# A change to a kernel

A Trainium2 kernel in raw Bass. Each change is traced through the code before it is run; then its result is given, and at the end why.

## The inputs

From the reference program:

~~~python
kernel_name = 'mk_xattn_seq_d4_seqx_r4_e2b37e'
~~~

The reference program's inputs, by name, type and shape:

~~~text
x: float32 [2, 1024, 256]
ctx_1024: float32 [2, 77, 256]
itok_BxS_0_255: int32 [2, 1024]
mask_Bx1x1xS2_if1: int32 [2, 1, 1, 77]
L0_xattn_w_qkv: float32 [256, 768]
L0_xattn_b_qkv: float32 [768]
L0_xattn_w_ckv: float32 [256, 512]
L0_xattn_b_ckv: float32 [512]
L0_xattn_g1: float32 [256]
L0_xattn_be1: float32 [256]
L0_xattn_g2: float32 [256]
L0_xattn_be2: float32 [256]
L0_xattn_gf: float32 [256]
L0_xattn_bf: float32 [256]
L0_xattn_w1: float32 [256, 1024]
L0_xattn_b1: float32 [1024]
L0_xattn_w2: float32 [1024, 256]
L0_xattn_b2: float32 [256]
L1_xattn_Wq: float32 [3, 256, 256]
L1_xattn_bq: float32 [3, 256]
L1_xattn_Wk: float32 [3, 256, 256]
L1_xattn_bk: float32 [3, 256]
L1_xattn_Wv: float32 [3, 256, 256]
L1_xattn_bv: float32 [3, 256]
L1_xattn_gamma: float32 [3, 256]
L1_xattn_beta: float32 [3, 256]
L1_xattn_Wff: float32 [3, 256, 256]
L1_xattn_bff: float32 [3, 256]
L2_xattn_gamma_q: float32 [256]
L2_xattn_gamma_kv: float32 [256]
L2_xattn_Wq: float32 [256, 256]
L2_xattn_Wk: float32 [256, 256]
L2_xattn_Wv: float32 [256, 256]
L2_xattn_Wo: float32 [256, 256]
L3_xattn_wv: float32 [16, 16]
L3_xattn_wk: float32 [16, 16]
L3_xattn_wq: float32 [16, 16]
L3_xattn_w_out: float32 [256, 256]
L3_xattn_b_out: float32 [256]
L3_xattn_g1: float32 [256]
L3_xattn_beta1: float32 [256]
L3_xattn_w_ff1: float32 [256, 1024]
L3_xattn_b_ff1: float32 [1024]
L3_xattn_w_ff2: float32 [1024, 256]
L3_xattn_b_ff2: float32 [256]
L3_xattn_g2: float32 [256]
L3_xattn_beta2: float32 [256]
~~~

## The kernel

This version passes the check below. Parts that the changes do not touch are left out, as marked.

~~~python
from contextlib import ExitStack
import concourse.bass as bass
from concourse import mybir
F32 = mybir.dt.float32
F32R = mybir.dt.float32r
BF16 = mybir.dt.bfloat16
I32 = mybir.dt.int32
ALU = mybir.AluOpType
ACT = mybir.ActivationFunctionType
AX = mybir.AxisListType
ds = bass.ds
B, T, D, F, SC = 2, 1024, 256, 1024, 77
P = 128
TOK = B * T
NT = TOK // P
TB = T // P
CH = 512
# ... lines 18 to 24 left out
NCOLS = 60
MASKED = -1.0e37
NEG1 = -4294967296.0
NEG3_ROUND = -9.972771014849226e+19
LOWEST = -3.0e38
Q_RUNS = [(0, 3), (0, 2), (0, 1)]
# ... lines 31 to 37 stand in the diff
         self.out) = s
class NormSems:
    def __init__(self, s):
        self.step, self.var_ready, self.std_ready, self.scale_ready, self.normed, self.weighted, self.finished = s
class TurnSems:
    def __init__(self, s):
        self.turned, self.taken = s
class SquareSems:
    def __init__(self, s):
        self.product2, self.taken2 = s
class FeedForwardSems:
    def __init__(self, s):
        self.hid_product, self.hid_ready, self.hid_used, self.added = s
class KeyMaskSems:
    def __init__(self, s):
        self.row_ready, self.turned, self.row_cast, self.stored, self.spread = s
class ProjectSems:
    def __init__(self, s):
        self.product, self.evacuated, self.split, self.step, self.v_product, self.v_taken, self.v_ready = s[0:7]
        self.stored, self.v_stored, self.first_part = s[7:11], s[11:15], s[15]
# ... lines 58 to 67 stand in the diff
class ValueItem:
    def __init__(self, mms, p, row, g, dst):
        self.mms, self.p, self.row, self.g, self.dst = mms, p, row, g, dst
class KeyTile:
    def __init__(self, c, kind, j, diag, q0, first, last, index):
        self.c, self.kind, self.j, self.diag, self.q0 = c, kind, j, diag, q0
        self.first, self.last, self.index = first, last, index
class Attention:
# ... lines 76 to 84 stand in the diff
def build(nc, a, out):
    with ExitStack() as ctx:
        program(nc, ctx, a, out)
def program(nc, ctx, a, out):
    def sb(name, shape, dt=F32):
        return ctx.enter_context(nc.sbuf_tensor(name, shape, dt))
    def lasting(prefix, n):
        return [ctx.enter_context(nc.semaphore(f"{prefix}_{i}")) for i in range(n)]
    sets = [[ctx.enter_context(nc.semaphore(f"set{r}_{i}")) for i in range(SEMAPHORES)] for r in range(3)]
    taken = {}
    def sems(stage, kind, count):
        n = taken.get(stage, 0)
        taken[stage] = n + count
        assert taken[stage] <= SEMAPHORES
        return kind(sets[stage % 3][n:n + count])
# ... lines 100 to 102 left out
    Y = sb("y_tok", [P, NT * D])
# ... lines 104 to 132 left out
    MP = sb("neg_max_parts", [32, 3, 3, P], BF16)
    MPR = sb("neg_max_parts_r", [16, 3, 2, P], F32R)
# ... lines 135 to 144 left out
    PS = ctx.enter_context(nc.psum_tensor("banks", [P, 8, CH], F32))
# ... lines 146 to 149 left out
    PB = XT[:, :].rearrange("p (s r h n) -> p s r h n", s=2, r=2, h=2)
# ... lines 151 to 168 left out
    def need(e, sem, value):
        if not (isinstance(value, int) and value <= 0):
            e.wait_ge(sem, value)
# ... lines 172 to 179 left out
    def row(R, names, name):
        return R[:, names.index(name), :]
    ld = LoadSems(lasting("load", 11))
# ... lines 183 to 201 left out
    def load_block3(e):
# ... lines 203 to 205 left out
        e.wait_ge(ld.cleared, 1)
# ... lines 207 to 237 left out
    def ln(stage):
        return sems(stage, NormSems, 7)
# ... lines 240 to 243 left out
    def ln_vector(e, s, src, mode, eps, add=None, weighted=None):
        def statistics(c):
# ... lines 246 to 260 left out
            elif mode == "unbiased":
                e.tensor_scalar(VE[:, v], var, D / (D - 1.0), None, ALU.mult).then_inc(s.var_ready, 1)
            else:
                e.tensor_scalar(VE[:, v], var, eps, None, ALU.add).then_inc(s.var_ready, 1)
        def scales(c):
# ... lines 266 to 275 left out
            e.scalar_tensor_tensor(NB[:, v], MV[:, v, 0], -1.0, RS[:, v], ALU.mult, ALU.mult).then_inc(s.scale_ready, 1)
# ... lines 277 to 289 left out
    def ln_gpsimd(e, s, z, g, dst):
        for c in range(NC):
            e.wait_ge(s.normed, c + 1)
            e.tensor_tensor(four(dst, c), four(z, c), wide(g), ALU.mult).then_inc(s.weighted, 1)
    def ln_scalar(e, s, src, dst, mode, tn=None, cols=None):
# ... lines 295 to 307 left out
    def ctx_rms_vector(e, s, g, eps):
# ... lines 309 to 321 left out
        for b in range(B):
            e.scalar_tensor_tensor(CTXN[0:SC, b, :], CTXN[0:SC, b, :], RS[0:SC, b:b + 1], g[0:SC, :],
                                   ALU.mult, ALU.mult).then_inc(s.normed, 1)
# ... lines 325 to 327 left out
    def turn_chunk(e, s, c, src, ready=None):
# ... lines 329 to 344 left out
    def turn_tensor(e, s, src, ready=None):
# ... lines 346 to 350 left out
    def turn_square_tensor(e, tn, sq, w, src, ready=None):
# ... lines 352 to 359 left out
    def turn_ctx_tensor(e, s, src, ready=None, value=1):
# ... lines 361 to 375 left out
    VT = [SCR[:, :], OT[:, :], VS[:, 1, P:P + CH], VS[:, 1, P + CH:P + 2 * CH]]
    def part(parts, it, i, k):
# ... lines 378 to 388 left out
    def project_tensor(e, s, sections):
        for is_feature, it, i in in_order(sections):
# ... lines 391 to 395 left out
            else:
                need(e, s.v_taken, i - 3)
                for sl, mms in it.mms:
                    for j, (l, r) in enumerate(mms):
                        m = e.matmul(PS[0:it.p, 4 + i % 4, sl], l, r, start=(j == 0), stop=(j == len(mms) - 1))
                m.then_inc(s.v_product, 1)
    def project_scalar(e, s, sections, parts):
        for is_feature, it, i in in_order(sections):
# ... lines 404 to 406 left out
            need(e, s.split, i - 1)
            e.activation(RBUF[:, i % 2, 0:it.n], PS[:, i % 4, 0:it.n], it.func, bias=it.bias).then_inc(s.evacuated, 1)
            if i >= 4:
                e.wait_ge(s.stored[i % 4], 16 * (i // 4))
            e.activation(part(parts, it, i, 0), PS[:, i % 4, 0:it.n], it.func, bias=it.bias).then_inc(s.first_part, 1)
    def project_vector(e, s, sections, parts, relu):
# ... lines 413 to 418 left out
        vw = 32 if parts == 3 else 64
        hv = D // (16 if parts == 3 else 64)
        if parts == 3:
# ... lines 422 to 424 left out
        def value(v, i):
# ... lines 426 to 428 left out
            dst = VT[i % 4][0:v.p, 0:hv * vw].rearrange("p (h w) -> p h w", w=vw)[:, :, 0:D // hv]
            src = PS[0:v.p, 4 + i % 4, 0:D].rearrange("p (h w) -> p h w", h=hv)
            if v.row is None:
                e.tensor_copy(dst, src).then_inc(s.v_taken, 1)
            else:
                r = v.row[0:v.p, :].rearrange("p (h w) -> p h w", h=hv)
                e.tensor_tensor(dst, src, r, ALU.add).then_inc(s.v_taken, 1)
            if relu:
                e.wait_ge(s.v_taken, i + 1)
                e.tensor_scalar(dst, dst, 0.0, None, ALU.max).then_inc(s.v_ready, 1)
        for is_feature, it, i in in_order(sections):
# ... lines 440 to 444 left out
            p1 = part(parts, it, i, 0)
            if parts == 3:
                p2, p3 = (part(parts, it, i, k) for k in (1, 2))
                step(e.tensor_tensor(r, r, p1, ALU.subtract))
                step(e.tensor_copy(p2, r))
                e.tensor_tensor(p3, r, p2, ALU.subtract).then_inc(s.split, 1)
            else:
                e.tensor_tensor(part(parts, it, i, 1), r, p1.bitcast(F32), ALU.subtract).then_inc(s.split, 1)
    def project_sync(e, s, sections, parts, relu, A):
        def stored_after(feat, val):
            for u in range(4):
                need(e, s.stored[u], 16 * ((feat + 3 - u) // 4))
            for u in range(4):
                need(e, s.v_stored[u], 16 * ((val + 3 - u) // 4))
# ... lines 459 to 464 left out
        def load(k, upto):
            if pieces[k] == 0:
                stored_after(*loads[k][2:])
                if k == 0:
                    e.wait_ge(A.s.cleared, 1)
            while pieces[k] < upto:
                loads[k][1](e, A, pieces[k])
                pieces[k] += 1
        for number, (is_feature, it, i) in enumerate(in_order(sections)):
            if is_feature:
                e.wait_ge(s.split, i + 1)
                src = P3[:, i % 4] if parts == 3 else P2[i % 4].bitcast(F32)
                e.dma_start(it.dst, src[:, :, 0:it.n]).then_inc(s.stored[i % 4], 16)
                nf += 1
            else:
                e.wait_ge(s.v_ready if relu else s.v_taken, i + 1)
                e.dma_start(it.dst, VT[i % 4][0:it.p, 0:it.g * 128].rearrange("p (g w) -> p g w", g=it.g))\
                    .then_inc(s.v_stored[i % 4], 16)
                nv += 1
            for k, x in enumerate(loads):
                if number + 1 >= x[0] and pieces[k] < LOAD_PIECES:
                    load(k, pieces[k] + 1)
        for k in range(len(loads)):
            if pieces[k] < LOAD_PIECES:
                load(k, LOAD_PIECES)
        stored_after(nf, nv)
    def project(stage):
        return sems(stage, ProjectSems, 16)
    def q_items(b, w, off, dst, bias, func, diag=False):
        its = []
        for half in range(T // CH):
            c = b * (T // CH) + half
            for m in range(KT):
# ... lines 498 to 501 left out
                its.append(FeatureItem(
                    mms=mms, n=CH, func=func, bias=0.0 if bias is None else COL[:, bias + m:bias + m + 1],
                    reverse=dst is k3_dst, dst=dst(b, m)[:, :, half * CH:(half + 1) * CH]))
        return its
    def c_items(w, off, dst, bias, func, diag=False):
        its = []
        for m in range(KT):
# ... lines 509 to 512 left out
            its.append(FeatureItem(
                mms=mms, n=B * SC, func=func, bias=0.0 if bias is None else COL[:, bias + m:bias + m + 1],
                reverse=dst is c3_dst, dst=dst(m)))
# ... lines 516 to 522 left out
    def v_items(b, w, off, rowv, dst, ngroup, tile0):
        its = []
        for t in range(b * TB, (b + 1) * TB):
            mms = [(XTF[:, k, t * P:(t + 1) * P], w[:, k, off:off + D]) for k in range(KT)]
            its.append(ValueItem(mms=[(slice(0, D), mms)], p=P, row=rowv, g=ngroup,
                                       dst=dst[b, :, :, t % TB + tile0, :].rearrange("g p w -> p g w")))
        return its
    def vc_items(w, off, rowv, dst, ngroup, diag=False):
        its = []
        for b in range(B):
            lhs = [CTXT[:, k, b * SC:(b + 1) * SC] for k in range(KT)]
            if diag:
                mms = [(slice(k * P, (k + 1) * P), [(lhs[k], w)]) for k in range(KT)]
            else:
                mms = [(slice(0, D), [(lhs[k], w[:, k, off:off + D]) for k in range(KT)])]
# ... lines 538 to 550 stand in the diff
        A.loop = self_keys and not masked
        A.ahead = 1 if self_keys else 2
        A.pairs = A.nh // 2
        A.tiles = []
# ... lines 555 to 560 stand in the diff
                                               first=i == 0, last=i == len(keys) - 1, index=len(A.tiles)))
        A.nt = len(A.tiles)
        A.nt0 = sum(t.c == 0 for t in A.tiles)
        A.steps = A.nt * A.pairs
        A.chunks = []
        if ctx_keys and not window:
            n, size = A.nh * TB, 5 if self_keys else 6
            A.chunks += [("ctx", i, min(size, n - i), 0) for i in range(0, n, size)]
        if self_keys:
            A.chunks += [("self", h, i, half) for h in range(A.nh) for i in range(TB) for half in range(2)
                         if not causal or i * P >= half * CH]
# ... lines 572 to 580 stand in the diff
            A.loads = 4
        A.first_loads = (4 if dh == 16 else 7) * (not self_keys)
        A.constants_kept = constants_kept
        return A
    def order(A, r):
        def products(dg):
            return [("A", dg, i) for i in range(len(A.chunks))]
        m = [("M", 1, 0)] * (not A.window)
# ... lines 589 to 592 left out
        o = [[] for _ in range(A.nt + 1)]
        late = int(A.sums)
# ... lines 595 to 600 left out
        start = 3 if A.self and A.dh == 64 else 0
        span = A.nt + 1 if A.ahead == 2 else A.nt - 4 if A.dh == 16 else A.nt - 2
# ... lines 603 to 605 left out
        o[min(A.nt0 + 1, A.nt)].insert(0, ("C", 0, 0))
        o[min(A.nt0 + 2, A.nt)] += [(w, 0, 0) for w in A.outs]
# ... lines 608 to 610 left out
    def numbered(A, i, r):
        def count(k):
            return sum(x[0] != "C" for items in A.work[k + 1] for x in items)
        first = sum(count(k) for k in range(-1, r))
        turn = sum(count(k + 1) for k in range(A.turn)) if A.loop else 0
        assert turn % 2 == 0
        n, res = 0, []
        for items in A.work[r + 1]:
            row = []
            for w, dg, k in items:
                row.append((w, dg, k, i * turn + (first + n), 6 + (first + n) % 2))
# ... lines 622 to 624 left out
    def each_step(A, e, run):
        run(0, -1)
        run(0, 0)
        if A.loop:
            with e.Fori(0, (A.n - 2) // A.turn) as i:
                for r in range(A.turn):
                    run(i, r + 1)
        else:
            for r in range(1, A.n - 1):
                run(0, r)
        run(0, A.n - 1)
        run(0, A.n)
    def loaded_value(A, i, k):
        return (i + (k // A.slots + 1)) * (16 * A.loads) + 16 * A.first_loads * (slot_of(A, k) == 0)
    def slot_of(A, k):
        return k % A.slots
# ... lines 641 to 643 left out
    def slot16(A, u):
        if A.self:
            at = u * (2048 + 2 * (P + T))
            q, k = STK1[:, at:at + 2048], STK1[:, at + 2048:at + 2048 + 2 * (P + T)]
        else:
            q, k = STK1[:, (u + 1) * 2048:(u + 2) * 2048], STK1[:, 0:2048]
        return q.bitcast(BF16).rearrange("p (h n) -> p h n", h=4), \
            k.bitcast(BF16).rearrange("p (h n) -> p h n", h=4 if A.self else 32)
    def slot64(A, u):
        if A.self:
            return [STK1[:, u * 8192 + 2048 * i:u * 8192 + 2048 * (i + 1)].rearrange("p (h n) -> p h n", h=2)
                    for i in range(4)]
        q = [STK1[:, u * 4096 + 2048 * i:u * 4096 + 2048 * (i + 1)] for i in range(2)]
        return [x.rearrange("p (h n) -> p h n", h=2) for x in q] + \
            [STK1[:, 12288 + 1024 * i:12288 + 1024 * (i + 1)].rearrange("p (h n) -> p h n", h=8) for i in range(2)]
    def head_of_k(A, g, h):
        if A.self:
            return h
        return g * A.nh + h if A.dh == 64 else (4 * (g % 2) + h) * 2 * B + g // 2 % 2 * B + g // 4
    def slot_v(A, g, u):
        return V_SLOTS[u] if A.self else VS1[:, g * P:(g + 1) * P]
    def load_group(e, A, g, u, pieces=(0, 1, 2, 3)):
        sem = A.s.loaded[u]
        if A.dh == 16:
            q, k = slot16(A, u)
            row = 0
            for piece, ((q0, q1), (k0, k1)) in enumerate(zip(Q_RUNS, K_RUNS)):
                sl = slice(row, row + 16 * (q1 - q0))
                row = sl.stop
                if piece not in pieces:
                    continue
                def rows(parts, a, b):
                    return parts[g // 2, a:b, :, 4 * (g % 2):4 * (g % 2) + 4, :].rearrange("k d h n -> (k d) h n")
                context = C3[k0:k1, :, 4 * (g % 2):4 * (g % 2) + 4, g // 2 % 2, g // 4].rearrange("k d h n -> (k d) h n")
                e.dma_start(q[sl, :, :], rows(Q3, q0, q1)).then_inc(sem, 16)
                if A.self:
                    e.dma_start(k[sl, :, P:P + T], rows(K3, k0, k1)).then_inc(sem, 16)
                    e.dma_start(k[sl, :, 0:SC], context).then_inc(sem, 16)
            if A.self and 3 in pieces:
                v = V16.rearrange("b g p t w -> (b g p) (t w)")
                e.dma_start(V_SLOTS[u][:, 128:1152], v[g * P:(g + 1) * P, 128:1152]).then_inc(sem, 16)
                e.dma_start(V_SLOTS[u][0:SC, 0:128], v[g * P:g * P + SC, 0:128]).then_inc(sem, 16)
        else:
            qa, qb, ka, kb = (x.bitcast(F32) for x in slot64(A, u))
            def rows(parts, part):
                return parts[part, g * P:(g + 1) * P, :].rearrange("(h d) n -> d h n", h=2)
            loads = [(0, qa[0:64], rows(Q2, 0)), (1, qa[64:P], rows(Q2, 1)), (2, qb[0:64], rows(Q2, 0))]
            if A.self:
                loads += [(0, ka[0:64], rows(K2, 0)), (1, ka[64:P], rows(K2, 0)), (2, kb[0:64], rows(K2, 1)),
                          (3, VS[:, u, 0:1024], V64.rearrange("b g p t w -> (b g) p (t w)")[g])]
            for piece, dst, src in loads:
                if piece in pieces:
                    e.dma_start(dst, src).then_inc(A.s.loaded[u + 2] if A.self and piece >= 2 else sem, 16)
    def load_context(e, A, piece):
        sem = A.s.loaded[0]
        if piece == 3:
            V = V16 if A.dh == 16 else V64
            e.dma_start(VS1[0:SC, 0:A.n * P].rearrange("p (g w) -> p g w", g=A.n),
                        V.rearrange("b g p t w -> p (b g) t w")[0:SC, :, 0, :]).then_inc(sem, 16)
        elif A.dh == 16:
            k = slot16(A, 0)[1]
# ... lines 705 to 708 left out
        else:
            ka, kb = (x.bitcast(F32) for x in slot64(A, 0)[2:])
            dst, part = [(ka[0:64], 0), (ka[64:P], 0), (kb[0:64], 1)][piece]
            for b in range(B):
                e.dma_start(dst[:, 4 * b:4 * b + 4, 0:SC],
                            C2[part, :, b].rearrange("(h d) n -> d h n", d=64)).then_inc(sem, 16)
    LOAD_PIECES = 4
    def load_first(e, A, piece):
# ... lines 717 to 727 stand in the diff
    def clear_slots(e, A):
        s = A.s
        if A.ctx:
            for u in range(A.slots if A.self else 1):
                fill(e, V_SLOTS[u][:, 0:P] if A.self else VS1[:, 0:A.n * P], 0.0)
        for u in range(0 if A.constants_kept else A.slots):
            if A.dh == 16:
                if A.self or u == 0:
                    k = slot16(A, u)[1]
                    fill(e, k[:, :, 0:P], 0.0)
                    fill(e, k[K16:K16 + M_ROWS, :, 0:SC], 1.0)
                if A.self:
                    fill(e, k[K16:K16 + M_ROWS, :, P:P + T], 1.0)
            else:
                qa, qb, ka, kb = (x.bitcast(F32) for x in slot64(A, u))
                fill(e, qb[64:96, :, :], 0.0)
                if A.self or u == 0:
                    if A.ctx:
                        fill(e, ka[:, :, :], 0.0)
                        fill(e, kb[0:64, :, :], 0.0)
                    fill(e, kb[64:96, :, :], 0.0)
                    fill(e, kb[64:66, :, 0:T if A.self else SC], 1.0)
# ... lines 750 to 758 stand in the diff
                if t.first:
                    if r > 0:
                        e.wait_ge(s.denominated, 2 * r + t.c - 1)
                    e.tensor_scalar(total, p, 1.0, None, ALU.mult)
                else:
                    e.tensor_tensor(total, total, p, ALU.add)
# ... lines 765 to 794 stand in the diff
            need(e, s.chunk_free, n - 1)
            if w == "A":
                v = slot_of(A, r + dg)
                if k == 0:
                    e.wait_ge(s.loaded[v], loaded_value(A, i, r + dg))
                kind, h, qt, half = A.chunks[k]
                q, keys = slot16(A, v) if A.dh == 16 else slot64(A, v)[0::2]
                rows = K16 if A.dh == 16 else P
                if kind == "ctx":
                    wide = SC if A.dh == 16 else SC + 1
                    for j in range(qt):
                        hj, tj = divmod(h + j, TB)
                        add_mask = A.masked and A.dh == 16
                        o = PS[:, bank, j * 80:j * 80 + wide]
                        m = e.matmul(o, q[0:rows, hj, tj * P:(tj + 1) * P],
                                     keys[0:rows, head_of_k(A, r + dg, hj), 0:wide], start=True, stop=not add_mask, skip_group_check=True)
# ... lines 811 to 814 left out
                else:
                    wide = min(CH, (qt + 1) * P - half * CH) if A.causal else CH
                    diag = A.causal and qt // 4 == half
                    k0 = half * CH + (P if A.dh == 16 else 0)
                    m = e.matmul(PS[:, bank, 0:wide], q[0:rows, h, qt * P:(qt + 1) * P], keys[0:rows, h, k0:k0 + wide],
                                 start=True, stop=not diag, skip_group_check=True)
                    if diag:
                        m = e.matmul(PS[:, bank, wide - P:wide], IDB[:, :], CM_S[:, :], start=False, stop=True,
                                     skip_group_check=True)
            elif w == "M":
                e.wait_ge(s.max_ready, i * A.turn + (r + dg + 1))
                m = e.transpose(PS[0:A.nh * TB, bank, 0:P], MX[:, 0:A.nh * TB], ID[:, :])
            else:
                e.wait_ge(s.copied, (i * A.turn + (r + dg)) * 2 + (k + 1))
                rows = OT[:, :] if w == "E" else OD[:, :]
                p = P if w == "E" else 64
                for j in range(4):
                    m = e.transpose(PS[:, bank, j * p:(j + 1) * p], rows[:, j * P:(j + 1) * P], ID[0:p, 0:p])
            m.then_inc(s.chunk_ready, 1)
        def scores(t, pair, i, r):
            st = t.index * A.pairs + pair
            need(e, s.gated if A.window else s.p_ready, (i * A.turn + r) * A.steps + (st - 1))
            for hh in range(2):
                h, bank = 2 * pair + hh, 2 * (st % 2) + hh
                o = PS[:, bank, 0:CH - t.q0]
                qs = slice(t.c * CH + t.q0, (t.c + 1) * CH)
                if A.dh == 16:
                    q, k = slot16(A, slot_of(A, r))
                    rows = K16 + M_ROWS * (not A.window)
# ... lines 844 to 846 left out
                    if t.diag:
                        m = e.matmul(PS[:, bank, 0:P], IDB[:, :], CM_T[:, :], start=False, stop=True, skip_group_check=True)
                else:
                    qa, qb, ka, kb = slot64(A, slot_of(A, r))
# ... lines 851 to 855 left out
        def with_v(t, part, i, r):
            if part == 0:
                e.wait_ge(s.p_ready, (i * A.turn + r) * A.steps + (t.index + 1) * A.pairs)
                if t.first:
                    need(e, s.copied, (i * A.turn + r - 1) * 2 + (t.c + 1) if A.dh == 16 else (i * A.turn + r) * 2 + t.c)
            bank = 4 + t.c if A.dh == 16 else 4
            w = P // A.nh
            vt = t.j + (1 if t.kind == "self" and A.dh == 16 else 0)
            V = slot_v(A, r, slot_of(A, r))[:, vt * P:(vt + 1) * P].rearrange("p (h w) -> p h w", h=A.nh)
            for h in range(part * A.pairs, (part + 1) * A.pairs):
                m = e.matmul(PS[w * h:w * (h + 1), bank, t.q0:CH], V[:, h, :],
                             PB[:, t.index % 2, h // 2, h % 2, 0:CH - t.q0], start=t.first, stop=t.last,
                             skip_group_check=True)
                if A.dh == 64 and A.ctx:
                    m = e.matmul(PS[32 * h:32 * (h + 1), 5, :], ONESC[:, :], PB[:, t.index % 2, 0, h, :],
                                 start=t.first, stop=t.last, skip_group_check=True)
            if part == 1:
                m.then_inc(s.pv_tile, 1)
        def denominators(g, c):
            e.wait_ge(s.summed, 2 * g + c + 1)
            need(e, s.copied, 2 * g + c)
            for h in range(2):
                m = e.matmul(PS[32 * h:32 * (h + 1), 5, :], ONES[:, :], PSUMS[:, c, h, :], start=True, stop=True,
                             skip_group_check=True)
            m.then_inc(s.denominated, 1)
        def run(i, r):
            work = numbered(A, i, r)
            if A.window and 0 <= r < A.n:
                e.wait_ge(s.loaded[slot_of(A, r)], loaded_value(A, i, r))
            if r == A.n and A.sums:
                denominators(r - 1, 1)
            if r in (-1, A.n):
                for x in work[0]:
                    if x[0] != "C":
                        chunk(*x, i, r)
                return
# ... lines 892 to 898 stand in the diff
                pieces = []
                if idx < A.nt:
                    pieces += [(scores, A.tiles[idx], k) for k in range(A.pairs)]
                if idx > 0:
                    pieces += [(with_v, A.tiles[idx - 1], k) for k in range(2)]
                chunks = [x for x in work[idx] if x[0] != "C"]
                done = 0
                for k, (piece, t, part) in enumerate(pieces):
                    piece(t, part, i, r)
                    upto = (k + 1) * len(chunks) // len(pieces)
                    for x in chunks[done:upto]:
                        chunk(*x, i, r)
                    done = upto
        each_step(A, e, run)
    def attention_scalar(e, A):
        s = A.s
        def run(i, r):
            if r in (-1, A.n):
                return
            g = i * A.turn + r
            for t in A.tiles:
                for pair in range(A.pairs):
                    st = t.index * A.pairs + pair
                    e.wait_ge(s.gated if A.window else s.s_ready, g * A.steps + (st + 1))
                    need(e, s.pv_tile, g * A.nt + (t.index - 1))
                    if A.sums:
                        need(e, s.tile_summed, g * A.nt + (t.index - 1))
                    dst = PB[:, t.index % 2, pair, :, 0:CH - t.q0]
                    if A.window:
                        e.activation(dst, dst, ACT.Square, scale=A.scale).then_inc(s.p_ready, 1)
                    else:
                        bias = 0.0
                        if A.masked:
                            b = g // (A.n // B)
                            col = b if t.kind == "ctx" else b * TB + t.j
                            bias = KB[:, col:col + 1]
                        e.activation(dst, PS[:, 2 * (st % 2):2 * (st % 2) + 2, 0:CH - t.q0], ACT.Exp, scale=A.scale,
                                     bias=bias).then_inc(s.p_ready, 1)
        each_step(A, e, run)
    def attention_vector(e, A):
# ... lines 939 to 943 left out
        def gate(t, r, g):
            st = t.index * A.pairs + r
            e.wait_ge(s.s_ready, g * A.steps + (st + 1))
            need(e, s.pv_tile, g * A.nt + (t.index - 1))
            win = MB[:, ds(g // (A.n // B) * T + t.c * CH, CH)].unsqueeze(1).broadcast_to([P, 2, CH])
            e.scalar_tensor_tensor(PB[:, t.index % 2, r, :, :], PS[:, 2 * (st % 2):2 * (st % 2) + 2, :], 0.0, win,
                                   ALU.max, ALU.mult).then_inc(s.gated, 1)
        def part_of_max(i, n, bank, g):
            kind, h, qt, half = A.chunks[i]
            if A.masked and A.dh == 64:
                need(e, s.chunk_free, n - 1)
            scratch = (SCR[:, :], WA[:, 5248:5248 + CH])[i % 2]
            if kind == "ctx":
                src = PS[:, bank, 0:qt * 80].rearrange("p (j n) -> p j n", j=qt)[:, :, 0:SC]
                if A.masked and A.dh == 64:
                    m = MB[:, ds(g // (A.n // B) * SC, SC)].unsqueeze(1).broadcast_to([P, qt, SC])
                    tmp = scratch[:, 0:qt * SC].rearrange("p (j n) -> p j n", j=qt)
                    e.tensor_tensor(tmp, src, m, ALU.add)
                    e.drain()
                    src = tmp
                e.tensor_reduce(maxf[:, h:h + qt, 2], src, AX.X, ALU.max).then_inc(s.chunk_free, 1)
            elif A.masked:
                k0 = g // (A.n // B) * T + half * CH
                e.tensor_tensor_reduce(scratch, PS[:, bank, :], MB[:, k0:k0 + CH], 1.0, LOWEST, ALU.add, ALU.max,
                                       maxp[:, h, qt, half:half + 1]).then_inc(s.chunk_free, 1)
            else:
                wide = min(CH, (qt + 1) * P - half * CH)
                e.tensor_reduce(maxp[:, h, qt, half:half + 1], PS[:, bank, 0:wide], AX.X, ALU.max).then_inc(s.chunk_free, 1)
            if i == len(A.chunks) - 1:
                e.drain()
                e.tensor_reduce(MX[:, 0:A.nh * TB].rearrange("p (h t) -> p h t", h=A.nh), maxp, AX.X, ALU.max)\
                    .then_inc(s.max_ready, 1)
# ... lines 976 to 997 stand in the diff
                e.tensor_scalar(rc, den, 1e-6, None, ALU.max)
                e.drain()
                den = rc
            r = e.reciprocal(rc, den)
            if A.query_mask:
                t0 = g // (A.n // B) * TB + 4 * c
                e.drain()
                r = e.tensor_tensor(rc, rc, QM[:, t0:t0 + 4].unsqueeze(2).broadcast_to([P, 4, A.nh]), ALU.mult)
            return r
        def output(w, n, bank, g, c):
            if w == "D":
                den = PS[:, bank, 0:256].rearrange("p (j h w) -> p j h w", j=4, h=2)[:, :, :, 0]
                reciprocal(den, g, c).then_inc(s.chunk_free, 1)
                return
            o = PS[:, bank, :].rearrange("p (j h w) -> p j h w", j=4, h=A.nh)
            if A.dh == 16:
# ... lines 1014 to 1017 left out
            dst = Y[:, :].rearrange("p (b c j g w) -> p b c j g w", b=B, c=2, j=4, g=per)[
                :, ds(b, 1), c, :, ds(g % per, 1), :].rearrange("p o j q (h w) -> p (o j q) h w", h=A.nh)
            rc = RC[:, 0:4 * A.nh].rearrange("p (j h) -> p j h", j=4).unsqueeze(3).broadcast_to([P, 4, A.nh, A.dh])
            e.tensor_tensor(dst, o[:, :, :, 0:A.dh], rc, ALU.mult).then_inc(s.chunk_free, 1)
        def run(i, r):
            g = i * A.turn + r
            for idx, items in enumerate(numbered(A, i, r)):
                if A.window and r not in (-1, A.n) and idx < A.nt:
                    for pair in range(A.pairs):
                        gate(A.tiles[idx], pair, g)
                for w, dg, k, n, bank in items:
                    if w == "C":
                        last = A.nt0 if k == 0 else A.nt
                        e.wait_ge(s.pv_tile, (g + dg) * A.nt + last)
                        if A.sums:
                            e.wait_ge(s.denominated, 2 * (g + dg) + k + 1)
                        if A.dh == 64:
                            e.tensor_copy(OD[:, :], PS[0:64, 5, :])
                        e.tensor_copy(OT[:, :], PS[:, 4 + k if A.dh == 16 else 4, :]).then_inc(s.copied, 1)
                        continue
                    e.wait_ge(s.chunk_ready, n + 1)
                    if w == "A":
                        part_of_max(k, n, bank, g + dg)
                    elif w == "M":
                        split_max((r + dg) % 3, bank)
                    else:
                        output(w, n, bank, g + dg, k)
        each_step(A, e, run)
    HID = Y[:, :].rearrange("p (m n) -> p m n", m=F // P)
    MT_F = F // P
    def ffn_tensor(e, s, w1, w2):
        def hidden(i):
            c, m = divmod(i, MT_F)
            need(e, s.hid_ready, i - 3)
            for k in range(KT):
                mm = e.matmul(PS[:, i % 4, :], w1[:, k, m * P:(m + 1) * P], XTF[:, k, c * CH:(c + 1) * CH],
                              start=k == 0, stop=k == KT - 1)
            mm.then_inc(s.hid_product, 1)
        def second(i):
            c, m = divmod(i, MT_F)
            e.wait_ge(s.hid_ready, i + 1)
            if m == 0:
                need(e, s.added, 2 * (c - 1))
            for t in range(4):
                mm = e.matmul(PS[:, 4 + 2 * (c % 2) + t // 2, t % 2 * D:(t % 2 + 1) * D], HID[:, m, t * P:(t + 1) * P],
# ... lines 1063 to 1070 left out
    def ffn_scalar(e, s, func, col):
        for i in range(NC * MT_F):
            e.wait_ge(s.hid_product, i + 1)
            need(e, s.hid_used, i - 7)
            m = i % MT_F
            e.activation(HID[:, m, :], PS[:, i % 4, :], func, bias=COL[:, col + m:col + m + 1]).then_inc(s.hid_ready, 1)
# ... lines 1077 to 1079 left out
    def ffn_vector(e, s, b2):
        add_row(e, b2)
        for c in range(NC):
            e.wait_ge(s.hid_used, (c + 1) * MT_F)
            for k in range(2):
                x = X[:, 4 * c + 2 * k:4 * c + 2 * k + 2, :]
                e.tensor_tensor(x, x, PS[:, 4 + 2 * (c % 2) + k, :].rearrange("p (t d) -> p t d", t=2), ALU.add)\
                    .then_inc(s.added, 1)
    def square_tensor(e, s, w, pairs_of_tiles):
        for j in pairs_of_tiles:
            need(e, s.taken2, j - 3)
            for t in range(2):
                for k in range(KT):
                    tt = 2 * j + t
                    m = e.matmul(PS[:, j % 4, t * D:(t + 1) * D], XTF[:, k, tt * P:(tt + 1) * P], w[:, k, :],
                                 start=k == 0, stop=k == KT - 1, skip_group_check=True)
            m.then_inc(s.product2, 1)
    def square_vector(e, s, bias=None, leaky=None):
        if bias is not None:
            add_row(e, bias)
        for j in range(NT // 2):
            e.wait_ge(s.product2, j + 1)
            o = PS[:, j % 4, :].rearrange("p (t d) -> p t d", t=2)
# ... lines 1103 to 1105 left out
            else:
# ... lines 1107 to 1110 left out
                e.scalar_tensor_tensor(z, y, 0.2, y, ALU.mult, ALU.max)
                e.drain()
                e.tensor_tensor(x, x, z, ALU.add)
    def key_masks_vector(e, layer):
# ... lines 1115 to 1117 left out
        if layer == 0:
# ... lines 1119 to 1122 left out
            e.tensor_scalar(KB[0:SC, 0:B], KZ[0:SC, 0:B], NEG1, None, ALU.mult)
        else:
            e.tensor_scalar(KZ[:, :], KSUM[:, :], 0.0, None, ALU.is_equal)
            e.drain()
            e.tensor_scalar(KB[:, :], KZ[:, :], NEG1, None, ALU.mult)
    turn = lambda n: sems(n, TurnSems, 2)
    sq = lambda n: sems(n, SquareSems, 2)
    ff = lambda n: sems(n, FeedForwardSems, 4)
    mk = lambda n: sems(n, KeyMaskSems, 5)
    L = [6 + 4 * l for l in range(3)]
    at0 = attention(3, 16, 8, ctx_keys=True, self_keys=True, causal=True, scale=0.25)
# ... lines 1134 to 1136 left out
    at2 = attention(20, 16, 8, ctx_keys=True, window=True, scale=0.25)
    at3 = attention(24, 16, 8, ctx_keys=True, scale=0.0625, masked=True)
    p0, p1, p2, p3 = project(2), [project(l + 1) for l in L], project(19), project(23)
# ... lines 1140 to 1143 left out
    tn0, tn0c, tn0f = turn(1), turn(1), turn(4)
    tn1, tn1f, m1 = [turn(l) for l in L], [turn(l + 3) for l in L], [mk(l) for l in L]
    tn2, tn2c, tn2o = turn(18), turn(18), turn(21)
    tn3, tn3c, tn3o, tn3f = turn(22), turn(22), turn(25), turn(26)
# ... lines 1148 to 1169 left out
    r3 = lambda n: RA[:, ROWS_L3.index(n), :]
# ... lines 1171 to 1174 left out
    def _(e):
# ... lines 1176 to 1179 left out
        project_sync(e, p0, sections0, 3, False, at0)
        nxt()
        attention_sync(e, at0)
# ... lines 1183 to 1186 left out
        for l in range(3):
# ... lines 1188 to 1204 left out
            project_sync(e, p1[l], sections1[l], 2, True, at1[l])
# ... lines 1206 to 1214 left out
        project_sync(e, p2, sections2, 3, False, at2)
        nxt()
        attention_sync(e, at2)
# ... lines 1218 to 1222 left out
        project_sync(e, p3, sections3, 3, False, at3)
        nxt()
        attention_sync(e, at3)
# ... lines 1226 to 1233 left out
        e.wait_ge(ld.out, 16 * NC)
    @block.gpsimd
    def _(e):
        nxt = lambda: next_stage(e, "gpsimd")
        load_pool(e)
        nxt()
# ... lines 1240 to 1246 stand in the diff
        nxt()
        e.memset(WA[:, 4608:4992], 0.0).then_inc(ld.cleared, 1)
        for l in range(3):
            nxt()
            clear_slots(e, at1[l])
            nxt()
            attention_gpsimd(e, at1[l])
            nxt()
            ln_gpsimd(e, ln1[l], Y3, row(RB, ROWS_L1, f"gamma{l}"), X)
            nxt()
# ... lines 1257 to 1268 stand in the diff
        nxt()
        nxt()
        ln_gpsimd(e, ln3o, Y3, r3("g2"), X)
    @block.tensor
    def _(e):
# ... lines 1274 to 1280 left out
        attention_tensor(e, at0)
# ... lines 1282 to 1286 left out
        for l in range(3):
# ... lines 1288 to 1290 left out
            e.transpose(PS[0:n, 0, 0:p], KZ[0:p, 0:n], ID[0:p, 0:p]).then_inc(m1[l].turned, 1)
            nxt()
            project_tensor(e, p1[l], sections1[l])
# ... lines 1294 to 1301 left out
        project_tensor(e, p2, sections2)
        nxt()
        attention_tensor(e, at2)
# ... lines 1305 to 1310 left out
        project_tensor(e, p3, sections3)
        nxt()
        attention_tensor(e, at3)
# ... lines 1314 to 1321 left out
    def _(e):
# ... lines 1323 to 1329 left out
        attention_scalar(e, at0)
# ... lines 1331 to 1336 left out
        for l in range(3):
# ... lines 1338 to 1340 left out
            e.activation(KZB[0:n, 0:p], PS[0:n, 0, 0:p], ACT.Copy, scale=NEG1 * 8).then_inc(m1[l].row_cast, 1)
            nxt()
            project_scalar(e, p1[l], sections1[l], 2)
# ... lines 1344 to 1352 left out
        project_scalar(e, p2, sections2, 3)
        nxt()
        attention_scalar(e, at2)
# ... lines 1356 to 1361 left out
        project_scalar(e, p3, sections3, 3)
        nxt()
        attention_scalar(e, at3)
# ... lines 1365 to 1373 left out
    def _(e):
# ... lines 1375 to 1380 left out
        attention_vector(e, at0)
# ... lines 1382 to 1388 left out
        for l in range(3):
# ... lines 1390 to 1392 left out
            project_vector(e, p1[l], sections1[l], 2, True)
# ... lines 1394 to 1471 left out
~~~

## The check

Each version is built for the chip and then run in the instruction-level simulator with its race detector on. The run must end, and the outputs must be finite and agree with the reference within bounds. A version can fail by a data race, a semaphore race, a deadlock, NaN or inf, wrong values, a read of memory that it has not written, or a refusal by the build. The simulator fills memory that was never written with NaN and refuses most reads of bytes that still belong to an earlier tile.

## Change 1, to the kernel above

~~~diff
--- before.py
+++ after.py
@@ -31,7 +31,7 @@
 K_RUNS = [(0, 3), (1, 3), (2, 3)]
 K16 = 96
 M_ROWS = 3
-SEMAPHORES = 21
+SEMAPHORES = 23
 class LoadSems:
     def __init__(self, s):
         (self.x, self.w0, self.w1a, self.w1b, self.w1c, self.w2, self.w3, self.ctx, self.masks, self.cleared,
@@ -58,10 +58,9 @@
 class AttentionSems:
     def __init__(self, s):
         (self.s_ready, self.p_ready, self.gated, self.pv_tile, self.copied, self.chunk_ready, self.chunk_free,
-         self.max_ready, self.max_split, self.cleared, self.sending) = s[0:11]
-        self.loaded = s[11:18]
-        if len(s) > 18:
-            self.summed, self.denominated, self.tile_summed = s[18:21]
+         self.max_ready, self.max_split, self.cleared, self.summed, self.denominated, self.tile_summed) = s[0:13]
+        self.loaded = s[13:20]
+        self.rows_sent = s[20:23]
 class FeatureItem:
     def __init__(self, mms, n, func, bias, reverse, dst):
         self.mms, self.n, self.func, self.bias, self.reverse, self.dst = mms, n, func, bias, reverse, dst
@@ -76,9 +75,6 @@
     def __init__(self, dh, n, ctx, self_keys, causal, window, scale, masked, query_mask):
         self.dh, self.n, self.ctx, self.self, self.causal = dh, n, ctx, self_keys, causal
         self.window, self.scale, self.masked, self.query_mask = window, scale, masked, query_mask
-class MaxRows:
-    def __init__(self, sems):
-        self.total, self.sems = [0] * len(sems), sems
 class Weights:
     def __init__(self, qkv=None, ckv=None, w1=None, w2=None, out=None, bd=None):
         self.qkv, self.ckv, self.w1, self.w2, self.out, self.bd = qkv, ckv, w1, w2, out, bd
@@ -538,13 +534,12 @@
             its.append(ValueItem(mms=mms, p=SC, row=rowv, g=ngroup,
                                        dst=dst[b, :, 0:SC, 0, :].rearrange("g p w -> p g w")))
         return its
-    m_rows = MaxRows(lasting("max_rows_slot", 3))
     def attention(stage, dh, groups, ctx_keys=False, self_keys=False, causal=False, window=False, scale=1.0,
                   masked=False, query_mask=False, constants_kept=False):
         A = Attention(dh=dh, n=groups, ctx=ctx_keys, self_keys=self_keys, causal=causal, window=window, scale=scale,
                             masked=masked, query_mask=query_mask)
         A.sums = dh == 64 and self_keys
-        A.s = sems(stage, AttentionSems, 21)
+        A.s = sems(stage, AttentionSems, 23)
         A.nh = 4 if dh == 16 else 2
         A.slots = (3 if self_keys else 7) if dh == 16 else (2 if self_keys else 3)
         A.turn = 3
@@ -555,6 +550,7 @@
         for c in range(2):
             n_self = 0 if not self_keys else 4 * (c + 1) if causal else TB
             keys = [("ctx", 0)] * ctx_keys + [("self", j) for j in range(n_self)]
+            keys.sort(key=lambda x: (x[0] == "self") + (x[0] == "self" and not (causal and x[1] >= 4 * c)))
             for i, (kind, j) in enumerate(keys):
                 diag = causal and kind == "self" and j >= 4 * c
                 A.tiles.append(KeyTile(c=c, kind=kind, j=j, diag=diag, q0=P * (j - 4 * c) if diag else 0,
@@ -572,9 +568,6 @@
         A.outs = ("E",) if dh == 16 else ("D", "E")
         A.parts = 3 if dh == 16 else 2
         A.work = [order(A, r) for r in range(-1, A.n + 1)]
-        A.rows_before = list(m_rows.total)
-        for g in range(0 if window else groups):
-            m_rows.total[g % 3] += 16 * A.parts
         q_loads, kv_loads = (3, 4 * (ctx_keys + self_keys)) if dh == 16 else (3, 4)
         A.loads = q_loads + kv_loads * self_keys
         if dh == 64 and self_keys:
@@ -717,11 +710,34 @@
         load_group(e, A, 0, 0, (piece,))
     def attention_sync(e, A):
         s = A.s
-        for g in range(1, A.n):
-            if A.self and g == 2:
-                e.wait_ge(m_rows.sems[0], 16 * A.parts + A.rows_before[0])
-            need(e, s.pv_tile, (g - A.slots + 1) * A.nt)
-            load_group(e, A, g, slot_of(A, g))
+        def load(g):
+            if g < A.n:
+                need(e, s.pv_tile, (g - A.slots + 1) * A.nt)
+                load_group(e, A, g, slot_of(A, g))
+        def send_rows(g):
+            u = slot_of(A, g)
+            e.wait_ge(s.loaded[u], loaded_value(A, 0, g))
+            if A.self and A.dh == 64:
+                e.wait_ge(s.loaded[u + 2], (g // A.slots + 1) * 48)
+            e.wait_ge(s.max_split, g + 1)
+            for part in range(A.parts):
+                if A.dh == 16:
+                    dst, src = slot16(A, u)[0][K16 + part:K16 + part + 1], MP[0:32, g % 3, part, :]
+                else:
+                    dst, src = slot64(A, u)[1][64 + part:65 + part].bitcast(F32), MPR[0:16, g % 3, part, :].bitcast(F32)
+                e.dma_start(dst.rearrange("o h (t n) -> o (h t) n", n=P), src).then_inc(s.rows_sent[g % 3], 16)
+        first = 1 if A.self else 2
+        lead = A.slots - 1 if A.self else 3
+        for g in range(1, first + 1):
+            load(g)
+        if not A.window:
+            send_rows(0)
+        for g in range(first + 1, lead + 1):
+            load(g)
+        for g in range(A.n - 1):
+            if not A.window:
+                send_rows(g + 1)
+            load(g + lead + 1)
     def fill(e, where, value):
         e.memset(where, value)
         e.drain()
@@ -750,9 +766,7 @@
         e.drain().then_inc(s.cleared, 1)
     def attention_gpsimd(e, A):
         s = A.s
-        if A.window:
-            return
-        def sum_tiles(r):
+        for r in range(A.n if A.sums else 0):
             for t in A.tiles:
                 e.wait_ge(s.p_ready, r * A.steps + t.index + 1)
                 p, total = PB[:, t.index % 2, 0, :, :], PSUMS[:, t.c, :, :]
@@ -765,30 +779,6 @@
                 e.drain().then_inc(s.tile_summed, 1)
                 if t.last:
                     e.sem_inc(s.summed, 1)
-                if t.index == A.nt - 3:
-                    send(0, r)
-        def run(i, r):
-            if A.sums and 0 <= r < A.n:
-                sum_tiles(r)
-            elif r < A.n:
-                send(i, r)
-        def send(i, r):
-            k = r + 1
-            if k >= A.n:
-                return
-            u = slot_of(A, k)
-            e.wait_ge(s.loaded[u], loaded_value(A, i, k))
-            if A.self and A.dh == 64:
-                e.wait_ge(s.loaded[u + 2], (k // A.slots + 1) * 48)
-            e.wait_ge(s.max_split, i * A.turn + (k + 1))
-            e.sem_inc(s.sending, 1)
-            for part in range(A.parts):
-                if A.dh == 16:
-                    dst, src = slot16(A, u)[0][K16 + part:K16 + part + 1], MP[0:32, k % 3, part, :]
-                else:
-                    dst, src = slot64(A, u)[1][64 + part:65 + part].bitcast(F32), MPR[0:16, k % 3, part, :].bitcast(F32)
-                e.dma_start(dst.rearrange("o h (t n) -> o (h t) n", n=P), src).then_inc(m_rows.sems[k % 3], 16)
-        each_step(A, e, run)
     def attention_tensor(e, A):
         s = A.s
         def chunk(w, dg, k, n, bank, i, r):
@@ -892,7 +882,7 @@
             if A.self and A.dh == 64:
                 e.wait_ge(s.loaded[slot_of(A, r) + 2], (r // A.slots + 1) * 48)
             if not A.window:
-                e.wait_ge(m_rows.sems[r % 3], (i + (r // 3 + 1)) * (16 * A.parts) + A.rows_before[r % 3])
+                e.wait_ge(s.rows_sent[r % 3], (i + (r // 3 + 1)) * (16 * A.parts))
             for idx in range(A.nt + 1):
                 if A.sums and (idx == A.nt0 + 1 or (idx == 1 and r > 0)):
                     denominators(r - (idx == 1), int(idx == 1))
@@ -976,22 +966,19 @@
         def split_max(v, bank):
             w = A.nh * TB
             mt = MT[0:w, :]
+            p1 = MP[0:w, v, 0, :] if A.dh == 16 else MPR[0:w, v, 0, :]
+            e.tensor_scalar(p1, PS[0:w, bank, 0:P], -1.0, None, ALU.mult)
             e.tensor_scalar(mt, PS[0:w, bank, 0:P], -1.0, None, ALU.mult).then_inc(s.chunk_free, 1)
             e.drain()
             if A.dh == 16:
-                p1, p2, p3 = (MP[0:w, v, k, :] for k in range(3))
-                e.tensor_copy(p1, mt)
-                e.drain()
+                p2, p3 = (MP[0:w, v, k, :] for k in (1, 2))
                 e.tensor_tensor(mt, mt, p1, ALU.subtract)
                 e.drain()
                 e.tensor_copy(p2, mt)
                 e.drain()
                 e.tensor_tensor(p3, mt, p2, ALU.subtract).then_inc(s.max_split, 1)
             else:
-                hi, lo = MPR[0:w, v, 0, :], MPR[0:w, v, 1, :]
-                e.tensor_copy(hi, mt)
-                e.drain()
-                e.tensor_tensor(lo, mt, hi.bitcast(F32), ALU.subtract).then_inc(s.max_split, 1)
+                e.tensor_tensor(MPR[0:w, v, 1, :], mt, p1.bitcast(F32), ALU.subtract).then_inc(s.max_split, 1)
         def reciprocal(den, g, c):
             rc = RC[:, 0:4 * A.nh].rearrange("p (j h) -> p j h", j=4)
             if A.window:
@@ -1240,7 +1227,6 @@
         nxt()
         clear_slots(e, at0)
         nxt()
-        attention_gpsimd(e, at0)
         nxt()
         ln_gpsimd(e, ln02, Y3, row(RA, ROWS_L0, "g2"), Y3)
         nxt()
@@ -1257,12 +1243,10 @@
         nxt()
         clear_slots(e, at2)
         nxt()
-        attention_gpsimd(e, at2)
         for _ in range(3):
             nxt()
         clear_slots(e, at3)
         nxt()
-        attention_gpsimd(e, at3)
         nxt()
         nxt()
         ln_gpsimd(e, ln3, Y3, r3("g1"), X)
~~~

### Trace

1. The hunks in order.
   - `SEMAPHORES` goes from 21 to 23, for three sets.
   - `AttentionSems` is renumbered: `sending` leaves, the sum semaphores take 10 to 12, `loaded` takes 13 to 19, and `rows_sent` takes 20 to 22.
   - `MaxRows`, `m_rows` and `rows_before` leave.
   - `keys.sort` reorders `A.tiles`.
   - `attention_sync` now sends the max rows (MP or MPR into q slots) between group loads.
   - `attention_gpsimd` keeps only the tile sums (PSUMS).
   - The tensor engine waits on `s.rows_sent[r % 3]`.
   - `split_max` writes part 1 straight from PSUM.
   - The gpsimd calls for at0, at2 and at3 leave.

2. Semaphore space. The sets grow from 63 to 69 and the three `max_rows_slot` leave, so the net is 3 more. The slices `s[0:13]`, `s[13:20]`, `s[20:23]` fill 23, and the tuple has 13 names. An attention stage took all 21 before, so it shares its set with no other stage kind, and 23 <= 23 holds in `assert taken[stage] <= SEMAPHORES`. Closed.

3. Do removed names survive? No printed line still uses `sending` or `m_rows`. The left-out lines cannot be judged.

4. Tile order. For at0 (causal, ctx) with c=0, every self key has j >= 0, so all sort to 1 and nothing moves. With c=1, ctx sorts to 0, j=4..7 to 1 and j=0..3 to 2, giving ctx, 4, 5, 6, 7, 0, 1, 2, 3. Is PSUM started over all columns? The first tile is ctx with q0=0, and `start=t.first` covers `t.q0:CH` = 0:512. The last tile is j=3, q0=0, with `stop` over the full width. Diagonal tiles add only to columns from q0. Softmax here uses one maximum subtracted up front, so the sum does not depend on order beyond rounding. `index=len(A.tiles)` is assigned after the sort, so the PB parity and step counts agree on all engines. Non-causal lists have equal self keys and a stable sort. Closed.

5. Sync order for at0: dh 16, self keys, n=8, slots=3, so `first`=1 and `lead`=2. The queue is load 1, send 0, load 2, then for g=0..6: send g+1, load g+3.
   - Send 0 needs `max_split` >= 1, from M in run -1, which uses group 0 only.
   - g=0: send 1 needs `max_split` >= 2. M for group 1 runs in tensor run 0 with dg=1, which needs load 1 and `rows_sent[0]` >= 48, both issued earlier. Load 3 needs `pv_tile` >= (3-3+1)*nt, so group 0 finished; group 0 needs nothing later in the sync queue.
   - g=3: send 4 needs `max_split` >= 5 from run 3, whose rows went out at g=2 and whose group 4 was loaded at g=1. Load 6 needs groups 0 to 3 finished.
   - g=6: send 7, and load 9 is skipped by `if g < A.n`.
   
   No cycle.

6. dh 64 with self keys: slots=2, `lead`=1. The queue is load 1, send 0, then send g+1, load g+2. Load 2 waits `pv_tile` >= nt; run 0 needs rows 0 and load 1 only. Send 1 needs M in run 0. The second semaphore wait, `(g // A.slots + 1) * 48`, matches the three DMAs with piece >= 2 (qb, kb, V). No cycle.

7. Context only (at3, slots=7, `ahead`=2): load 1, load 2, send 0, load 3, then send g+1, load g+4. If run g takes products of group g+2, that group is loaded before send g+1 blocks. Run -1 may touch groups 0 and 1, and load 1 precedes send 0. For n=8, load 7 comes at g=3 with `pv_tile` >= nt, when group 0 can finish. at2 skips the sends by `if not A.window`, and its loads reach 7. No cycle.

8. Tensor wait values. In the Fori, i=0..1 and r=1..3. At i=1, r=3 the group is 6: `rows_sent[0]`, (1+2)*48=144, from groups 0, 3 and 6. The last run has r=7: `rows_sent[1]`, 144, from 1, 4 and 7. For dh 64, 16*`A.parts` = 32 per group, two DMAs. Counts agree.

9. Can increments of group g+3 meet the wait of group g? The Trainium skill's DMA page warns that two DMAs in flight on one semaphore can fill each other's count. Send g+3 waits `max_split` >= g+4, which follows M of group g+3 in tensor run g+2. The tensor engine passed its full `rows_sent` wait in run g before that. All parts of one group are waited for together at the full sum. Closed. The same chain orders the rewrite of MP slot g%3 after its DMA read.

10. Writes into q. For dh 16, rows 96 to 98 of slot u are written; `Q_RUNS` fills 48+32+16 = 96 rows, and product chunks read `q[0:96]`, so they are disjoint. Earlier readers of those rows are the scores of group g-slots; the `pv_tile` wait of load g on this same queue orders them first, with_v following scores through `p_ready`. For dh 64, rows 64 and 65 of qb are written after `fill(e, qb[64:96...` in an earlier stage, with sync waiting `A.s.cleared` in `project_sync`. Dtypes match on both sides (BF16, or both viewed as F32), so no cast is asked of the hardware queue. Closed.

11. The dropped `if A.self and g == 2` wait. Was it a hazard guard? It held load 2 until group 0's rows had landed. Load 2 writes slot 2 for dh 16, not the slot the rows go to; for dh 64 it writes slot 0, guarded by `pv_tile` >= nt, which follows the tensor wait on those rows. No printed hazard remains.

12. `split_max`. p1 = MP part 0 (bf16) = round(-x), previously round of mt = -x: the same value. Vector may read PSUM as its single tensor input and write bf16 or F32R to SBUF. `chunk_free` sits on the second PSUM read; the Trainium skill gives VectorE as strict FIFO, with the next op not starting until the pipe drains, so the first read is finished by then. The `e.drain()` after both writes precedes `mt - p1`. In the dh 64 branch the final subtract carries `max_split`, and p1 was drained before it. MT is rewritten only by the same engine, and the `e.drain()` in `part_of_max` after the last product chunk stands between one `split_max` and the next. Closed.

13. Gpsimd. `range(A.n if A.sums else 0)` uses plain r; the dh 64 stage ran unrolled before too, since its sums used r without i. Its p_ready, `denominated`, `tile_summed` and `summed` lines are unchanged. The removed waits belonged to `send` and reappear in `send_rows`. In the other stages gpsimd only calls `nxt()`; that body is left out, but at2 already returned early there.

14. Weighing: no printed line yields a cycle, an uncovered read or an unordered reuse. The riskiest new access is the row DMA into a q slot from the sync queue, blocking later loads; it closes on `e.wait_ge(s.max_split, g + 1)` with the next group already loaded, and on the tensor wait on `rows_sent`. The remaining doubt is in left-out lines (`order`, `next_stage`). Forecast: the version passes.

Verdict before the run: it passes the check (chance of passing: 84 in 100).

### Result

The version passed the check.

## Why change 1 passed

A near version deadlocked:

~~~text
DeadlockException: Deadlock detected!
simulate(): machine quiescent with 16 timeline(s) still parked — deadlock:
  Core 0: PE waits for ACT, ACT waits for PE.
  The program has branches, so an instruction said to be still to come may never run.
  Core 0: PE is stuck at I-2909 (Matmult, kernel.py:799): set0_15 (Sem115) is 0 and must be >= 176. ACT I-11104 (Activation, kernel.py:407) would add 1, but comes 738 instructions after I-9798, where ACT is stuck; 43 more instructions would add to it.
[cut]
~~~

From that version to this one:

~~~diff
--- before.py
+++ after.py
@@ -733,5 +733,5 @@
         if not A.window:
             send_rows(0)
-        for g in range(first + 1, lead + (not A.self)):
+        for g in range(first + 1, lead + 1):
             load(g)
         for g in range(A.n - 1):
~~~

The easiest place to break is the seam in `attention_sync` between its opening loads and its steady loop. The loop issues `load(g + lead + 1)`, so from g=0 it begins at group `lead + 1`; everything up to `lead` must already be issued. `for g in range(first + 1, lead + 1):` does that. For at0, `first`=1 and `lead`=2, so it loads group 2, and the loop continues at 3.

The near version used `lead + (not A.self)`. With self keys this gives `range(2, 2)`: group 2 is never loaded. The message fits exactly. at0 is stage 3, so it uses `sets[0]`; `self.loaded = s[13:20]` makes set0_15 `loaded[2]`. Its target is (3 + 8) * 16 = 176, and its value was 0. Sync cannot recover: `send_rows(2)` waits on the same semaphore before load 5, the next user of slot 2. The ACT increment named belongs, likely, to a later project stage reusing set0_15 as `first_part`; it is not the missing load.

Other shapes are unaffected: without self keys both ranges end at `lead + 1`, and for dh 64 with self keys both are empty.

The deciding rule comes from the code: each group waited for must be loaded earlier on a queue that can progress.

The trace in hindsight. The forecast was right. Step 5 decided it: it lists load 1, send 0, load 2, then load g+3, exactly the sequence the near version broke.

Step 2 is false in "it shares its set with no other stage kind": `sets[stage % 3]` gives stages 3 and 15 the same set, the latter a project stage. Only the stage count is exclusive.

Step 12 is false in "the next op not starting until the pipe drains": the VectorE page says an op that is not held starts earlier.

Step 7 rested on the left-out `order` for "Run -1 may touch groups 0 and 1"; step 13 on the left-out dh 64 definition and `next_stage`. The pass settles the simulated order and values of those; chip behaviour was not run.

To carry over. When loads move into a software-pipelined loop on one queue, list the group numbers from the opening range and the steady loop for each configuration, and check that none is skipped before its first wait.
